# A change to a kernel

A Trainium2 kernel in raw Bass. Each change is traced through the code before it is run; then its result is given, and at the end why.

## The inputs

From the reference program:

~~~python
kernel_name = 'mk_seq_preln_d1_jaxref_r8_e30e4d'
~~~

The reference program's inputs, by name, type and shape:

~~~text
L0_attn_resid_stream: float32 [4, 1024, 128]
L0_attn_attn_mask: int32 [2, 256]
L0_attn_W_q: float32 [16, 128, 64]
L0_attn_W_k: float32 [16, 128, 64]
L0_attn_W_v: float32 [16, 128, 64]
L0_attn_W_o: float32 [16, 64, 128]
L0_attn_b_q: float32 [16, 64]
L0_attn_b_k: float32 [16, 64]
L0_attn_b_v: float32 [16, 64]
L0_attn_b_o: float32 [128]
L0_attn_ln_w: float32 [128]
L0_attn_ln_b: float32 [128]
L0_ffn_enc_W: float32 [128, 256]
L0_ffn_enc_b: float32 [256]
L0_ffn_s2c_W: float32 [256, 64]
L0_ffn_s2c_b: float32 [64]
L0_ffn_rW1: float32 [64, 64]
L0_ffn_rb1: float32 [64]
L0_ffn_rW2: float32 [64, 8]
L0_ffn_rb2: float32 [8]
L0_ffn_We1: float32 [8, 64, 128]
L0_ffn_be1: float32 [8, 128]
L0_ffn_We2: float32 [8, 128, 64]
L0_ffn_be2: float32 [8, 64]
L0_ffn_c2s_W: float32 [64, 256]
L0_ffn_c2s_b: float32 [256]
L0_ffn_dec_W: float32 [256, 128]
L0_ffn_dec_b: float32 [128]
L0_ffn_ln_g: float32 [128]
L0_ffn_ln_b: float32 [128]
~~~

## The kernel

This version passes the check below. Parts that the changes do not touch are left out, as marked.

~~~python
from contextlib import ExitStack
import numpy as np
import concourse.bass as bass
from concourse import mybir
F32 = mybir.dt.float32
F32R = mybir.dt.float32r
ACT = mybir.ActivationFunctionType
ALU = mybir.AluOpType
AXIS_X = mybir.AxisListType.X
P = 128
B, S, D = 4, 1024, 128
NH, DH = 16, 64
HP = NH // 2
STEPS = B * HP
QT = S // P
UNITS = 2 * QT
NT = B * S // P
CH = 512
NC = B * S // CH
TC = CH // P
# ... lines 21 to 23 left out
TR = 32
EPS = 1e-5
GSTEPS = 14
DMA = 16
SPREADS = 2
BIG = 3.0e38
RING = 4
def build_program(nc, a, out):
    with ExitStack() as ctx:
        def sb(name, shape, dt=F32):
            return ctx.enter_context(nc.sbuf_tensor(name, shape, dt))
        def sem(name):
            return ctx.enter_context(nc.semaphore(name))
        X = sb("X", [P, NT, D])
# ... lines 38 to 44 left out
        BV = sb("BV", [P, NH * DH])
        BVT = sb("BVT", [P, HP])
        BO = sb("BO", [P, D])
        BQK = sb("BQK", [P, NH])
        BQKS = sb("BQKS", [P, 2])
        QKSCALE = sb("QKSCALE", [P, 1])
        LNW = sb("LNW", [P, 1])
        LNB = sb("LNB", [P, 1])
        EPST = sb("EPST", [P, 1])
        EPS4 = sb("EPS4", [P, 1])
        WQK, XTB = sb("WQK", [P, 2, P]), sb("XTB", [P, S])
        XW = sb("XW", [P, S])
        WF = sb("WF", [P, S + 2 * P], F32R)
        RAW = sb("RAW", [P, 4, CH])
        QS = sb("QS", [P, 2, S], F32R)
        KHP, KLP = (sb(name, [P, 2, 2, S], F32R) for name in ("KHP", "KLP"))
        KH, KL = ([x[:, i] for i in range(2)] for x in (KHP, KLP))
        V = sb("V", [P, QT, P])
        VR = sb("VR", [P, P // TR, QT, P])
        SSB = [sb(f"SSB{i}", [P, S]) for i in range(2)]
        PRS = sb("PRS", [P, 2 * (1 + 2 + 3 + 4) * P])
        PRL = [sb(f"PRL{i}", [P, S]) for i in range(RING)]
# ... lines 67 to 70 left out
        RSB = sb("RSB", [P, 2, CH])
        OT = sb("OT", [P, CH])
        PTZ = sb("PTZ", [P, QT * 9 * P + 2 * CH + P])
        ZN = [PTZ[:, QT * 9 * P + i * CH:QT * 9 * P + (i + 1) * CH] for i in range(2)]
        def exps_of(n):
            w = (n // 2 + 1) * P
            if n >= UNITS // 2:
                return PRL[n % RING][:, 0:w]
# ... lines 79 to 81 left out
        def turned_of(n):
            t, h = n // 2, n % 2
            w = (t + 1) * P
            r = t if h == 0 else QT - 1 - t
            c0 = r * 9 * P + h * (r + 1) * P
            return PTZ[:, c0:c0 + w]
        def turned_block(h, kt, j, rows):
            key = slice(kt * P + j * TR, kt * P + (j + 1) * TR)
            step = (9 + h) * P
            tiles = PTZ[rows, h * P:h * P + QT * step].rearrange("p (r c) -> p r c", c=step)
# ... lines 92 to 102 stand in the diff
        DECW = XW[:, 512:768].rearrange("p (m d) -> p m d", m=HB)
        C2SW = XW[:, 768:1024]
        wv = WV[:, :, :].rearrange("p h e -> p (h e)")
# ... lines 106 to 111 left out
        ENCB, S2CB, RB1 = BV[:, 0:2], BV[:, 2:3], BV[:, 3:4]
        RW2, RB2, BE1 = BV[:, 8:16], BV[:, 16:24], BV[:, 24:32]
        C2SB, BE2 = BV[:, 32:34], BV[:, 64:128]
        WE1 = WF[:, 0:S].rearrange("p (e h) -> p e h", e=E)
        RW1 = WF[:, S:S + P]
        BE2H, BE2L = WF[:, S + P:S + P + M], WF[:, S + P + M:S + 2 * P]
        SPREAD = KL[0][:, 0, :].rearrange("p (e m) -> p e m", e=E)
        GSTACK = KL[0][:, 1, P:P + CH]
        HIGH = KL[0][:, 0, :]
        HIGH1 = KL[0][:, 1, 0:P]
        ONES = BV[:, 128:256]
        FST = BV[:, 256:256 + 6 * NT].rearrange("p (t c) -> p t c", c=6)
        FMV = BV[:, 448:448 + 2 * NT].rearrange("p (t c) -> p t c", c=2)
        FSD, FRS = BV[:, 512:512 + NT], BV[:, 544:544 + NT]
        CH_ = [KH[0][:, i, 0:CH] for i in range(2)]
        CL_ = [KH[0][:, i, CH:S] for i in range(2)]
        tiled = lambda f: f.rearrange("p (t d) -> p t d", d=P)
        YF, YT = tiled(RAW[:, 0, :]), RAW[:, 1, :]
        ET = [RAW[:, 2 + i, :] for i in range(2)]
        C32, T1 = (V[:, i * TC:(i + 1) * TC, :].rearrange("p t d -> p (t d)") for i in range(2))
        GP = tiled(PRS[:, 0:CH])
        small = lambda i, n=TC * E: PRS[:, CH + i:CH + i + n]
# ... lines 134 to 137 left out
        GR, EQ = (PRS[:, 2 * CH + 256 * i:2 * CH + 256 * i + TC * E * E].rearrange("p (t e f) -> p t e f", e=E, f=E) for i in range(2))
        F = [PTZ[:, i * CH:(i + 1) * CH] for i in range(12)]
        H, GH, O, SMT = F[0:2], F[2:6], F[6], F[7:9]
        DT, DD = tiled(F[10]), tiled(F[11])
        NRM, PRO, OUT = tiled(SSB[0][:, 0:CH]), tiled(SSB[0][:, CH:S]), tiled(SSB[1][:, 0:CH])
        ST2, MV2, SD2, RS2 = (sb("ST2", [P, TC, 6]), sb("MV2", [P, TC, 2]), sb("SD2", [P, TC]), sb("RS2", [P, TC]))
        SP_ = [ctx.enter_context(nc.psum_tensor(f"SPS{i}", [P, S], F32)) for i in range(2)]
# ... lines 145 to 151 stand in the diff
        x_loaded = [sem(f"x_loaded{b}") for b in range(B)]
        scale_set = sem("scale_set")
        mask_step = sem("mask_step")
# ... lines 155 to 161 stand in the diff
        x_staged = [sem(f"x_staged{c}") for c in range(2)]
        keys_spread = [sem(f"keys_spread{c}") for c in range(2)]
        qk_filled = sem("qk_filled"); qk_evac = sem("qk_evac")
        v_filled = sem("v_filled"); v_evac = sem("v_evac")
        q_rounded = sem("q_rounded"); k_rounded = sem("k_rounded"); q_split = sem("q_split"); k_split = sem("k_split")
        s_filled = sem("s_filled"); s_masked = sem("s_masked"); exp_done = sem("exp_done")
# ... lines 168 to 171 left out
        bias_filled = sem("bias_filled"); bias_ready = sem("bias_ready")
# ... lines 173 to 201 left out
        NORM_TILES = (slice(0, QT), slice(QT, NT))
# ... lines 203 to 213 left out
        def stage_x(sp, it, c):
            part = bass.ds(((it // HP) % B) * S + c * CH, CH)
            sp.wait_ge(v_filled, it * 2 + c - 1)
            sp.nop(nofuse=True)
            sp.dma_start(XTB[:, c * CH:(c + 1) * CH], xt_dram[:, part]).then_inc(x_staged[c], DMA)
        def stage(sp, it):
            pair = it % HP
            if not (isinstance(it, int) and it == 0):
                sp.wait_ge(qk_evac, it * 4)
                sp.nop(nofuse=True)
            sp.dma_start(WQK[:, :, 0:DH], a["W_q"][bass.ds(pair * 2, 2), :, :].rearrange("h d e -> d h e")).then_inc(staged, DMA)
            sp.dma_start(WQK[:, :, DH:P], a["W_k"][bass.ds(pair * 2, 2), :, :].rearrange("h d e -> d h e")).then_inc(staged, DMA)
            if not (isinstance(it, int) and it == 0):
                sp.dma_start(BQKS[:, :], BQK[:, bass.ds(pair * 2, 2)]).then_inc(staged, DMA)
        def spread(sp, it, par, c):
            part = slice(c * CH, (c + 1) * CH)
            sp.wait_ge(k_split, it * 4 + 2 * c + 2)
            for x in (KH[par], KL[par]):
                sp.dma_start(x[0:DH, :, part].bitcast(F32), x[DH:P, :, part].bitcast(F32)).then_inc(keys_spread[c], DMA)
        def store_v(sp, it, par):
            sp.wait_ge(v_evac, it * 2 + 2)
            sp.dma_start(v_dram[par], V[:, :, :].rearrange("p t c -> p (t c)")).then_inc(v_stored[par], DMA)
        def spread_v(sp, it, half, par, c):
            sp.wait_ge(v_stored[par], (half + 1) * DMA)
            sp.nop(nofuse=True)
            if not (isinstance(it, int) and it == 0):
                sp.wait_ge(pv_done, (it - 1) * QT + (c + 1) * TC)
# ... lines 241 to 244 left out
        def spread_sums(sp, it):
# ... lines 246 to 249 left out
            for h in range(2):
                sp.dma_start(RSB[h * DH:(h + 1) * DH, :, :], rcp_dram[h].rearrange("g r c -> g (r c)").partition_broadcast(DH)).then_inc(r_spread, DMA)
        @block.sync
        def _(sp):
            x_tiles = a["x"].rearrange("b (t p) d -> p (b t) d", p=P)
            def load_x(b):
                sp.dma_start(X[:, b * QT:(b + 1) * QT, :], x_tiles[:, b * QT:(b + 1) * QT, :]).then_inc(x_loaded[b], DMA)
# ... lines 257 to 259 left out
            sp.dma_start(BQK[0:DH, :], a["b_q"].rearrange("h e -> e h"), allow_slow_non_contiguous=True).then_inc(bqk_loaded, DMA)
            sp.dma_start(BQK[DH:P, :], a["b_k"].rearrange("h e -> e h"), allow_slow_non_contiguous=True).then_inc(bqk_loaded, DMA)
# ... lines 262 to 266 left out
            sp.dma_start(WO[:, :, :], a["W_o"].rearrange("(p h) e d -> (h e) p d", h=2)).then_inc(wo_loaded, DMA)
            sp.dma_start(BO[:, :], a["b_o"].partition_broadcast(P)).then_inc(wo_loaded, DMA)
            sp.dma_start(BVT[:, :], a["b_v"].rearrange("(p h) e -> (h e) p", h=2), allow_slow_non_contiguous=True).then_inc(wo_loaded, DMA)
# ... lines 270 to 287 stand in the diff
                    store_v(sp, 0, 0)
                else:
                    spread_sums(sp, it - 1)
                if last:
                    load_ffn()
                else:
                    stage(sp, it + 2)
# ... lines 295 to 311 stand in the diff
                for dst, src in [(WE1_RAW[r], a["We1"].rearrange("e m h -> m e h")) for r in (slice(0, M), slice(M, P))] + \
                        [(W2, a["We2"].rearrange("e h m -> h e m")), (DECW, a["dec_W"].rearrange("(m p) d -> p m d", p=P)),
                         (C2SW[0:M], a["c2s_W"]), (C2SW[M:P], a["c2s_W"]), (ENCW, a["enc_W"]),
# ... lines 315 to 330 left out
            spread_sums(sp, STEPS - 1)
# ... lines 332 to 336 left out
                store(c)
            sp.wait_ge(stored, NC * DMA)
        def split_q(gp, it, s):
# ... lines 340 to 350 stand in the diff
            h, c = s % 2, s // 2
# ... lines 352 to 360 stand in the diff
            gp.wait_ge(out_copied, it * 2 + g + 1)
            xs = X[:, bass.ds((it // HP) * QT + g * TC, TC), :]
            gp.tensor_tensor(xs, xs, OT[:, :].rearrange("p (t d) -> p t d", d=D), ALU.add).then_inc(out_evac, 1)
        @block.gpsimd
        def _(gp):
# ... lines 366 to 370 left out
            gp.affine_select(out=MASK[:, S - P:S], in_=MASK[:, S - P:S], compare_op=ALU.is_ge, fill=BIG,
# ... lines 372 to 374 left out
            gp.wait_ge(lower_set, 1)
            gp.affine_select(out=LOWER[:, :, :], in_=LOWER[:, :, :], compare_op=ALU.is_gt, fill=0.0,
                             base=0, pattern=[[1, E], [-1, E]], channel_multiplier=0).then_inc(lower_set, 1)
# ... lines 378 to 402 stand in the diff
                if not last:
                    for s in (2, 3):
                        split_q(gp, it + 1, s)
                    gp.wait_ge(q_split, it * 4 + 8)
# ... lines 407 to 412 stand in the diff
                gp.tensor_tensor(YF, X[:, bass.ds(c * TC, TC), :],
                                 FMV[:, bass.ds(c * TC, TC), 0:1].broadcast_to([P, TC, D]), ALU.subtract).then_inc(f_centred, 1)
                gp.wait_ge(f_centred, k + 1)
                gp.tensor_tensor(YF, YF, FRS[:, bass.ds(c * TC, TC)].unsqueeze(2).broadcast_to([P, TC, D]), ALU.mult).then_inc(f_y, 1)
            def finish(c):
                gp.wait_ge(g_y, c + 1)
                gp.tensor_tensor(PRO, NRM, LNG.unsqueeze(1).broadcast_to([P, TC, D]), ALU.mult).then_inc(nrm_free, 1)
                gp.wait_ge(nrm_free, c + 2)
                gp.tensor_tensor(OUT, PRO, LNBB.unsqueeze(1).broadcast_to([P, TC, D]), ALU.add).then_inc(f_shifted, 1)
                gp.wait_ge(f_shifted, c + 1)
                gp.tensor_tensor(OUT, OUT, X[:, bass.ds(c * TC, TC), :], ALU.add).then_inc(f_out, 1)
                gp.wait_ge(stored, (c + 1) * DMA)
            gp.wait_ge(f_weights, 1)
            gp.tensor_tensor(SPREAD[0:2 * LOW], IDENT[0:2 * LOW, 0:E].unsqueeze(2).broadcast_to([2 * LOW, E, P]),
                             IDENT[0:2 * LOW, LOW:LOW + E].unsqueeze(2).broadcast_to([2 * LOW, E, P]), ALU.add).then_inc(f_spread, 1)
# ... lines 428 to 430 left out
            add_out(gp, STEPS - 1, 0)
            add_out(gp, STEPS - 1, 1)
            gp.wait_ge(exp_done, STEPS * UNITS)
# ... lines 434 to 439 left out
                else:
                    finish(c - 1)
            each_chunk(gp, chunk)
# ... lines 443 to 451 stand in the diff
        def side(x, it):
            if isinstance(it, int):
                return x[:, it % 2]
# ... lines 455 to 457 left out
        def pe_qk(pe, it, s, bank):
            h, c = s % 2, s // 2
            pe.matmul(bank, WQK[:, h, :], XTB[:, c * CH:(c + 1) * CH], start=True, stop=True).then_inc(qk_filled, 1)
        def pe_v(pe, it, s, bank):
            for k in range(TC):
                t = s * TC + k
                last = pe.matmul(bank[:, k * P:(k + 1) * P], XTB[:, t * P:(t + 1) * P],
                                 WV[:, bass.ds((it % HP) * 2, 2), :].rearrange("p h e -> p (h e)"), start=True, stop=True)
            last.then_inc(v_filled, 1)
        def pe_scores(pe, it, n):
            t, h = n // 2, n % 2
            w = (t + 1) * P
            q, kh, kl = QS[:, h, t * P:(t + 1) * P], side(KHP, it)[:, h, :], side(KLP, it)[:, h, :]
            for c0 in range(0, w, CH):
                wc = max(min(CH, w - c0), 256)
                pe.matmul(SP_[n % 2][:, c0:c0 + wc], q, kh[:, c0:c0 + wc], start=True, stop=False)
                last = pe.matmul(SP_[n % 2][:, c0:c0 + wc], q, kl[:, c0:c0 + wc], start=False, stop=True)
            last.then_inc(s_filled, 1)
        def pe_values(pe, it, *blocks):
            for kt in blocks:
                if kt == 0:
                    pe.wait_ge(turned, it * UNITS + UNITS)
# ... lines 480 to 482 left out
                for j in range(P // TR):
                    for i in range(P // TR):
                        rows = slice(i * TR, (i + 1) * TR)
                        for h in range(2):
                            last = pe.matmul(ZB[h * DH:(h + 1) * DH, i, kt * TR:QT * TR], VR[rows, j, kt, h * DH:(h + 1) * DH],
                                             turned_block(h, kt, j, rows), start=(kt == 0 and j == 0),
                                             stop=(kt == QT - 1 and j == P // TR - 1))
                last.then_inc(pv_done, 1)
        def pe_out(pe, it, g, bank):
            pe.wait_ge(zn_done, it * 4 + 4)
            for i in range(TC):
                last = pe.matmul(bank[:, i * P:(i + 1) * P], ZN[g][:, i * P:(i + 1) * P],
                                 WO[:, bass.ds(it % HP, 1), :].rearrange("p o d -> p (o d)"), start=True, stop=True)
# ... lines 496 to 502 stand in the diff
        def pe_step(pe, it, first, last):
            def scores(*units):
                for n in units:
                    if n in (0, UNITS // 2):
                        c = n // (UNITS // 2)
                        pe.wait_ge(keys_spread[c], spread_count(it))
                        pe.wait_ge(q_split, it * 4 + 2 * c + 2)
                    wait(pe, s_masked, it * UNITS + n - 1)
                    pe_scores(pe, it, n)
            def qk(s):
                if last:
# ... lines 514 to 532 stand in the diff
            def values(*blocks):
                if first:
                    return
                if blocks[0] == 0:
                    if last:
                        pe.wait_ge(out_copied, it * 2 - 2)
                        pe.wait_ge(v_evac, it * 2 + 2)
                    else:
                        pe.wait_ge(qk_evac, it * 4 + 8)
                pe_values(pe, it - 1, *blocks)
            def out_of(g):
                if not first:
                    pe_out(pe, it - 1, g, TB[g])
# ... lines 546 to 564 stand in the diff
            scores(13)
            values(6, 7)
# ... lines 567 to 605 left out
        def pe_hidden(pe, c, par, e):
            wait(pe, f_relu, c * E + e - 1)
            pe.matmul(TB[e % 2][:, :], WE1[:, e, :], CH_[par], start=True, stop=False)
            pe.matmul(TB[e % 2][:, :], WE1[:, e, :], CL_[par], start=False, stop=True).then_inc(f_h, 1)
# ... lines 610 to 614 left out
        def pe_experts(pe, c, p):
# ... lines 616 to 618 left out
            for e in (2 * p, 2 * p + 1):
                last = pe.matmul(Z[(e % 2) * M:(e % 2 + 1) * M, :], W2[:, e, :], GH[e % 4], start=(p == 0), stop=(e == E - 1))
            if p == E // 2 - 1:
                for be2 in (BE2H, BE2L):
                    last = pe.matmul(Z[0:M, :], be2[0:2 * LOW], GSTACK[0:2 * LOW], start=False, stop=be2 is BE2L)
            last.then_inc(f_w2, 1)
        def pe_c2s(pe, c, m, bank=MB):
            if m == 0:
                pe.wait_ge(f_o, c + 1)
            elif bank is MB:
                pe.wait_ge(f_smt, c * 2 + 1)
            pe.matmul(bank[:, :], C2SW[:, m * P:(m + 1) * P], O, start=True, stop=True).then_inc(f_c2s, 1)
        def pe_decode(pe, c):
            pe.wait_ge(f_smt, c * 2 + 2)
            for k in range(TC):
                for m in range(HB):
                    last = pe.matmul(MB[:, k * P:(k + 1) * P], SMT[m][:, k * P:(k + 1) * P], DECW[:, m, :], start=(m == 0), stop=(m == HB - 1))
            last.then_inc(f_dec, 1)
        @block.tensor
        def _(pe):
            pe.wait_ge(pool_const, 1)
            turn_norm(pe, 0)
# ... lines 641 to 657 stand in the diff
            pe_step(pe, STEPS - 1, False, True)
            it = STEPS - 1
            pe.wait_ge(s_masked, STEPS * UNITS)
            pe.wait_ge(f_weights, 7)
            pe.matmul(GB[0][:, 0:D], ONES, DECW[:, 0, :], start=True, stop=False)
            pe.matmul(GB[0][:, 0:D], ONES, DECW[:, 1, :], start=False, stop=True)
            pe.matmul(GB[0][:, D:D + 8], S2CW[:, 0, :], ONES[:, 0:8], start=True, stop=False)
            pe.matmul(GB[0][:, D:D + 8], S2CW[:, 1, :], ONES[:, 0:8], start=False, stop=True).then_inc(f_sums, 1)
            pe_norm_turn(pe, 0)
            pe.wait_ge(out_copied, STEPS * 2 - 2)
# ... lines 668 to 676 left out
            pe_out(pe, it, 0, Z)
            pe_out(pe, it, 1, MB)
            pe.wait_ge(f_biases, 2)
            def chunk(c, par, first, last):
# ... lines 681 to 687 left out
                if first:
                    pe.wait_ge(f_spread, 1)
                    pe.wait_ge(out_copied, STEPS * 2)
# ... lines 691 to 720 left out
            each_chunk(pe, chunk)
            pe_c2s(pe, NC - 1, 0)
# ... lines 723 to 731 stand in the diff
            v.transpose(turned_of(n), exps_of(n)).then_inc(turned, 1)
        def dve_reciprocal(v, it, par):
            v.wait_ge(exp_done, it * UNITS + UNITS)
            sums = RCP[:, :, :].rearrange("p g (t s) -> p g t s", t=TC)[:, :, :, 0:2]
            v.reciprocal(sums, L[:, par * UNITS:(par + 1) * UNITS].rearrange("p (g t h) -> p g t h", g=2, h=2)).then_inc(rcp_done, 1)
            v.wait_ge(rcp_done, it + 2)
            v.transpose(RT[:, :, :].rearrange("p g c -> p (g c)"), RCP[:, :, :].rearrange("p g c -> p (g c)")).then_inc(rcp_turned, 1)
        def dve_zn(v, it, k):
            g, banks = k % 2, slice(2 - k // 2 * 2, 4 - k // 2 * 2)
            v.wait_ge(pv_done, it * QT + QT)
            v.wait_ge(r_spread, it * (2 * DMA) + 2 * DMA)
            v.nop(nofuse=True)
            v.tensor_tensor(ZN[g].rearrange("p (t i r) -> p i t r", i=P // TR, r=TR)[:, banks],
                            ZB[:, banks, g * P:(g + 1) * P].rearrange("p i (t r) -> p i t r", r=TR),
                            RSB[:, g, :].rearrange("p (i t r) -> p i t r", t=TC, r=TR)[:, banks], ALU.mult).then_inc(zn_done, 1)
        def dve_bias(v):
            v.wait_ge(bias_filled, 1)
            v.tensor_tensor(BO[:, :], BO[:, :], TB[0][:, 0:D], ALU.add).then_inc(bias_ready, 1)
        def dve_prepare(v, n):
            if n == 0:
                v.wait_ge(f_high, 2)
                v.tensor_tensor(WF[M:P, 0:S], XTB[M:P, :], HIGH[M:P].bitcast(F32), ALU.subtract).then_inc(f_weights, 1)
            if n == 1:
                v.wait_ge(f_high, 4)
                v.tensor_tensor(RW1[M:P], RW1_RAW[M:P], HIGH1[M:P].bitcast(F32), ALU.subtract).then_inc(f_weights, 1)
                v.tensor_copy(BE2H[0:2 * LOW], BE2[0:2 * LOW]).then_inc(f_high, 1)
                v.wait_ge(f_high, 5)
                v.tensor_tensor(BE2L[0:2 * LOW], BE2[0:2 * LOW], BE2H[0:2 * LOW].bitcast(F32), ALU.subtract).then_inc(f_weights, 1)
                for w in (ENCB, C2SB, S2CW, DECW):
                    v.tensor_scalar(w, w, 0.5, None, ALU.mult).then_inc(f_weights, 1)
        def dve_biases(v):
            v.wait_ge(f_sums, 1)
            v.tensor_tensor(DECB, DECB, GB[0][:, 0:D], ALU.add).then_inc(f_biases, 1)
            v.tensor_tensor(S2CB, S2CB, GB[0][:, D:D + 1], ALU.add).then_inc(f_biases, 1)
        def f_norm_stats(v, tiles):
            for t in tiles:
                v.bn_stats(FST[:, t, :], X[:, t, :]).then_inc(f_stats, 1)
            for t in tiles:
                v.wait_ge(f_stats, t + 1)
                v.bn_aggr(FMV[:, t, :], FST[:, t, :]).then_inc(f_aggr, 1)
        def f_norm_scale(v, i):
            v.wait_ge(f_sd, i + 1)
            v.reciprocal(FRS[:, FNORM[i]], FSD[:, FNORM[i]]).then_inc(f_rs, 1)
        def dve_mask(v, it, par, n):
            w = (n // 2 + 1) * P
            v.wait_ge(s_filled, it * UNITS + n + 1)
            wait(v, exp_done, it * UNITS + n - 1)
# ... lines 779 to 784 stand in the diff
            def turn(*units):
                for n in units:
# ... lines 787 to 790 left out
            def stats(n):
                if last:
                    if n == 1:
                        v.wait_ge(out_evac, (STEPS - HP) * 2 + 1)
# ... lines 795 to 797 left out
                    dve_reciprocal(v, it - 1, 1 - par)
            def zn(k):
# ... lines 800 to 816 stand in the diff
            stats(2)
            turn(0, 1)
            stats(3)
            mask(7)
            mask(8)
            turn(2, 3)
            stats(4)
            mask(9)
            mask(10)
            turn(4, 5)
            stats(5)
            mask(11)
            turn(6, 7)
            mask(12)
# ... lines 831 to 850 left out
        def gates_1(v, c):
            v.wait_ge(f_lg, c + 1)
            s = c * GSTEPS
            v.tensor_tensor(LG, per(A1[:, 0:TC * E]), RB2.unsqueeze(1).broadcast_to([P, TC, E]), ALU.add).then_inc(gate_step, 1)
# ... lines 855 to 857 left out
            v.tensor_tensor(LM, LG, MX.unsqueeze(2).broadcast_to([P, TC, E]), ALU.subtract).then_inc(gate_step, 1)
        def gates_2(v, c, beside):
# ... lines 860 to 863 left out
            def step(op, n):
                op.then_inc(gate_step, 1)
                if n in beside:
                    beside[n]()
                v.wait_ge(gate_step, s + n)
# ... lines 869 to 881 left out
            v.tensor_tensor(twice(GP), G1.unsqueeze(2).broadcast_to([P, TC, 2, E]),
                            RG.unsqueeze(2).unsqueeze(3).broadcast_to([P, TC, 2, E]), ALU.mult).then_inc(f_gates, 1)
        def dve_gates_low(v, c):
            low = slice(LOW, 2 * LOW)
            v.wait_ge(f_ghigh, c + 1)
            v.tensor_tensor(GSTACK[low], GB[0][low], GSTACK[low].bitcast(F32), ALU.subtract).then_inc(f_glow, 1)
        def dve_low(v, c, par):
            v.wait_ge(f_c32, c * 2 + 2)
            v.tensor_tensor(CL_[par], C32, CH_[par].bitcast(F32), ALU.subtract).then_inc(f_cl, 1)
        def dve_gate(v, c, e):
# ... lines 892 to 894 left out
            v.tensor_tensor(GH[e % 4], H[e % 2], GB[e % 2], ALU.mult).then_inc(f_gh, 1)
        def dve_decoded(v, c):
            v.wait_ge(f_dec, c + 1)
            v.tensor_tensor(DD, tiled(MB[:, :]), DECB.unsqueeze(1).broadcast_to([P, TC, D]), ALU.add).then_inc(f_d, 1)
        def dve_out_stats(v, c):
            v.wait_ge(f_dt, c + 1)
            for k in range(TC):
                v.bn_stats(ST2[:, k, :], DT[:, k, :]).then_inc(g_stats, 1)
            for k in range(TC):
                v.wait_ge(g_stats, c * TC + k + 1)
                v.nop(nofuse=True)
                v.bn_aggr(MV2[:, k, :], ST2[:, k, :]).then_inc(g_aggr, 1)
        def dve_out_norm(v, c):
            v.wait_ge(g_sd, c + 1)
            v.reciprocal(RS2[:, :], SD2[:, :]).then_inc(g_rs, 1)
            v.wait_ge(g_rs, c + 1)
            v.wait_ge(nrm_free, c + 1)
            for k in range(TC):
                last = v.tensor_scalar(NRM[:, k, :], DT[:, k, :], MV2[:, k, 0:1], RS2[:, k:k + 1], ALU.subtract, ALU.mult)
            last.then_inc(g_y, 1)
        @block.vector
        def _(v):
            v.memset(QKSCALE[0:DH, :], -(DH ** -0.5)).then_inc(scale_set, 1)
            v.memset(QKSCALE[DH:P, :], 1.0).then_inc(scale_set, 1)
# ... lines 919 to 962 stand in the diff
                dve_turn(v, it, n)
            dve_reciprocal(v, it, 1)
# ... lines 965 to 971 left out
            def chunk(c, par, first, last):
# ... lines 973 to 981 left out
                if first:
                    v.wait_ge(out_evac, STEPS * 2 + 1)
# ... lines 984 to 1000 left out
        def norm_out(act, b):
            for r in range(2):
                act.wait_ge(xt_turned, 2 * b + r + 1)
                act.activation(XST[b][:, r * CH:(r + 1) * CH], NB[b][r], ACT.Identity,
                               bias=LNB[:, 0:1], scale=LNW[:, 0:1]).then_inc(xt_ready, 1)
        def act_qk(act, it, s, bias, bank):
            h, c = s % 2, s // 2
            act.wait_ge(qk_filled, it * 4 + s + 1)
            if not (isinstance(it, int) and it == 0):
                act.wait_ge(q_split, (it - 1) * 4 + s + 1)
                act.wait_ge(k_split, (it - 1) * 4 + s + 1)
                act.nop(nofuse=True)
            act.activation(RAW[:, s, :], bank, ACT.Identity, bias=bias[:, h:h + 1], scale=QKSCALE[:, 0:1]).then_inc(qk_evac, 1)
        def weight_halves(act, r):
            act.wait_ge(f_loaded, FFN_LOADS * DMA)
            raw, high, stack = ((XTB[:, :], HIGH, WF[:, 0:S]), (RW1_RAW, HIGH1, RW1))[r // 2]
            if r % 2 == 0:
                act.activation(high, raw, ACT.Copy).then_inc(f_high, 1)
            else:
                act.activation(stack[0:M], raw[0:M], ACT.Copy).then_inc(f_high, 1)
        def f_deviations(act, i):
            act.wait_ge(f_aggr, FNORM[i].stop)
            act.activation(FSD[:, FNORM[i]], FMV[:, FNORM[i], 1], ACT.Sqrt, bias=EPST[:, 0:1]).then_inc(f_sd, 1)
        def act_exp(act, it, par, n):
            w = (n // 2 + 1) * P
            col = par * UNITS + n
            act.wait_ge(s_masked, it * UNITS + n + 1)
            wait(act, turned, it * UNITS + (n + 1 - RING if n >= UNITS // 2 + RING else n + 1 + RING - UNITS if n >= UNITS // 2 else n + 1 - UNITS))
            act.activation(exps_of(n), SSB[n % 2][:, 0:w], ACT.Exp, bias=NM[:, col:col + 1], scale=-1.0,
                           accum_out=L[:, col:col + 1]).then_inc(exp_done, 1)
        def act_v(act, it, s, bank):
            act.wait_ge(v_filled, it * 2 + s + 1)
            act.activation(V[:, s * TC:(s + 1) * TC, :], bank.rearrange("p (t d) -> p t d", d=P), ACT.Copy).then_inc(v_evac, 1)
# ... lines 1034 to 1037 left out
        def act_step(act, it, half, par, first, last):
            def exps_to(n0, n1):
                for n in range(n0, n1):
                    act_exp(act, it, par, n)
            def qk(s):
                if not last:
                    act_qk(act, it + 1, s, BQKS, ZB[:, (s + 2) % 4, :])
            def out_of(g):
                if not first:
                    act_out(act, it - 1, g, TB[g])
            def v_of(s):
                if not last:
                    if s == 0:
                        act.wait_ge(v_stored[par], (half + 1) * DMA)
                    act_v(act, it + 1, s, ZB[:, 2 + s, :])
# ... lines 1053 to 1069 stand in the diff
            v_of(0)
            if last:
                weight_halves(act, 3)
            exps_to(13, 14)
# ... lines 1074 to 1077 left out
            exps_to(14, 15)
            out_of(1)
            exps_to(15, 16)
        @block.scalar
        def _(act):
            act.wait_ge(scale_set, 4)
            act.activation(NSD2[:, 0:1], EPST[:, 0:1], ACT.Sqrt).then_inc(ln_sd, 1)
            def norm_deviations(i, t):
                act.wait_ge(ln_aggr, t.stop)
                act.activation(NSD[:, t], NMV[:, t, 1], ACT.Sqrt, bias=EPST[:, 0:1]).then_inc(ln_sd, 1)
                act.wait_ge(ln_step, i * 5 + 3)
                act.activation(NSD2[:, t], NVAR[:, t], ACT.Sqrt, bias=EPST[:, 0:1]).then_inc(ln_sd, 1)
            norm_deviations(0, NORM_TILES[0])
            act.wait_ge(ln_loaded, 2 * DMA)
# ... lines 1092 to 1108 stand in the diff
            def turn_of(k):
                act.wait_ge(f_turned, k + 1)
                act.activation(YT, A0, ACT.Copy).then_inc(f_yt, 1)
            def encoded(c):
                for m, bank in ((0, A1), (1, A0)):
                    act.wait_ge(f_enc, c * 2 + m + 1)
                    act.activation(ET[m], bank, ACT.Tanh, bias=ENCB[:, m:m + 1], scale=0.5).then_inc(f_et, 1)
            def cont(c, par):
                act.wait_ge(f_s2c, c + 1)
                wait(act, f_cl, c)
                act.activation(C32, A1, ACT.Identity, bias=S2CB).then_inc(f_c32, 1)
                act.activation(CH_[par], A1, ACT.Identity, bias=S2CB).then_inc(f_c32, 1)
            def routed(c):
                act.wait_ge(f_r1, c + 1)
                act.activation(T1, A0, ACT.Tanh, bias=RB1).then_inc(f_t1, 1)
# ... lines 1124 to 1129 left out
            def hidden(c, e):
                act.wait_ge(f_h, c * E + e + 1)
                wait(act, f_gh, c * E + e - 1)
                act.activation(H[e % 2], TB[e % 2][:, :], ACT.Relu, bias=BE1[:, e:e + 1]).then_inc(f_relu, 1)
            def experts(c):
                act.wait_ge(f_w2, c * 4 + 4)
                act.activation(O, Z[:, :], ACT.Copy).then_inc(f_o, 1)
            def out_hidden(c, m, bank=MB):
                act.wait_ge(f_c2s, c * 2 + m + 1)
                act.activation(SMT[m], bank[:, :], ACT.Tanh, bias=C2SB[:, m:m + 1], scale=0.5).then_inc(f_smt, 1)
            def decoded(c):
                act.wait_ge(f_d, c + 1)
                act.activation(DT, DD, ACT.Tanh, scale=0.5).then_inc(f_dt, 1)
            def out_deviation(c):
                act.wait_ge(g_aggr, (c + 1) * TC)
                act.activation(SD2[:, :], MV2[:, :, 1], ACT.Sqrt, bias=EPS4[:, 0:1]).then_inc(g_sd, 1)
# ... lines 1146 to 1212 left out
~~~

## The check

Each version is built for the chip and then run in the instruction-level simulator with its race detector on. The run must end, and the outputs must be finite and agree with the reference within bounds. A version can fail by a data race, a semaphore race, a deadlock, NaN or inf, wrong values, a read of memory that it has not written, or a refusal by the build. The simulator fills memory that was never written with NaN and refuses most reads of bytes that still belong to an earlier tile. The race detector takes semaphore waits and drains, with what follows from them, as order. Queue order serves between TensorE's matmuls and transposes, except in the row-tile case below; on another engine it does not order a compute instruction's write after an earlier compute instruction's read, whatever the distance. It also counts as data races, when nothing orders them, two engines on one PSUM bank and 32-partition quadrant, reads included; two matmuls from different row tiles of one tiling mode into one bank and quadrant; and two Pool instructions in which different Q7 cores both read or both write the same 16 partitions, the cores being counted from each operand's start partition. A wait on an engine's compute instruction covers its earlier compute instructions. Most reads of SBUF or PSUM bytes last written under another tensor's name are refused, padding included.

## Change 1, to the kernel above

~~~diff
--- before.py
+++ after.py
@@ -92,11 +92,11 @@
             if h == 0:
                 return tiles[:, kt:QT, key]
             return tiles[:, 0:QT - kt, key][:, ::-1, :]
-        NST = PRL[3][:, 0:6 * NT].rearrange("p (t c) -> p t c", c=6)
-        NMV = PRL[3][:, 6 * NT:8 * NT].rearrange("p (t c) -> p t c", c=2)
-        NSD, NRS, NVAR, NSD2, NRS2, NSCALE = (PRL[3][:, (8 + i) * NT:(9 + i) * NT] for i in range(6))
-        NY = [t[:, :].rearrange("p (t d) -> p t d", d=D) for t in (SSB[0], SSB[1], SSB[0], PRL[2])]
-        XST = [XTB[:, :]] + [PTZ[:, i * S:(i + 1) * S] for i in range(B - 1)]
+        NST = BV[:, 0:6 * NT].rearrange("p (t c) -> p t c", c=6)
+        NMV = BV[:, 6 * NT:8 * NT].rearrange("p (t c) -> p t c", c=2)
+        NSD, NRS, NVAR, NSD2, NRS2, NSCALE = (BV[:, (8 + i) * NT:(9 + i) * NT] for i in range(6))
+        NY = [t.rearrange("p (t d) -> p t d", d=D) for t in (SSB[0][:, :], XW[:, :], PRL[3][:, :], RSB[:, :, :].rearrange("p g c -> p (g c)"))]
+        XST = [XTB[:, :], turned_of(UNITS - 2), turned_of(UNITS - 1), PTZ[:, QT * 9 * P:QT * 9 * P + 2 * CH]]
         LOWER = sb("LOWER", [P, E, E])
         WE1_RAW = XTB[:, :].rearrange("p (e h) -> p e h", e=E)
         W2 = XW[:, 0:E * M].rearrange("p (e m) -> p e m", e=E)
@@ -145,7 +145,8 @@
         ZB = ctx.enter_context(nc.psum_tensor("ZB", [P, P // TR, CH], F32))
         TB, Z, MB = [ZB[:, 0, :], ZB[:, 1, :]], ZB[:, 2, :], ZB[:, 3, :]
         NB = [(SP_[0][:, 0:CH], SP_[0][:, CH:S]), (SP_[1][:, 0:CH], SP_[1][:, CH:S])]
-        NB += [NB[0], (TB[0], TB[1])]
+        NB = [NB[0], (TB[0], TB[1]), (Z, MB), (TB[0], TB[1])]
+        QKB = [MB, Z, SP_[1][:, 0:CH], SP_[1][:, CH:S]]
         GB = [SP_[0][:, 0:CH], SP_[0][:, CH:S]]
         A0, A1 = SP_[1][:, 0:CH], SP_[1][:, CH:S]
         wv_loaded = sem("wv_loaded"); wo_loaded = sem("wo_loaded"); bqk_loaded = sem("bqk_loaded")
@@ -155,7 +156,7 @@
         pool_const = sem("pool_const")
         ln_loaded = sem("ln_loaded")
         ln_stats = sem("ln_stats"); ln_aggr = sem("ln_aggr"); ln_sd = sem("ln_sd"); ln_step = sem("ln_step")
-        ln_y = sem("ln_y")
+        ln_y = sem("ln_y"); ln_centred = sem("ln_centred"); ln_y3 = sem("ln_y3")
         xt_turned = sem("xt_turned"); xt_ready = sem("xt_ready"); bo_added = sem("bo_added")
         xt_stored = [sem(f"xt_stored{b}") for b in range(B)]
         staged = sem("staged")
@@ -270,18 +271,11 @@
             def store_xt(b):
                 sp.wait_ge(xt_ready, 2 * b + 2)
                 sp.dma_start(xt_dram[:, b * S:(b + 1) * S], XST[b]).then_inc(xt_stored[b], DMA)
-            store_xt(0)
-            sp.wait_ge(xt_stored[0], DMA)
+            spread(sp, 0, 0, 0)
             sp.wait_ge(pool_const, 3)
             stage(sp, 1)
-            for c in range(2):
-                spread(sp, 0, 0, c)
-            for c in range(2):
-                stage_x(sp, 1, c)
-            for b in range(1, B):
-                store_xt(b)
-            for b in range(1, B):
-                sp.wait_ge(xt_stored[b], DMA)
+            spread(sp, 0, 0, 1)
+            store_xt(0)
             def body(it, half, par, first, last):
                 nhalf = half + 1 if par else half
                 if first:
@@ -295,17 +289,24 @@
                     spread(sp, it + 1, 1 - par, 0)
                     spread(sp, it + 1, 1 - par, 1)
                 spread_v(sp, it, half, par, 0)
+                if first:
+                    for b in range(1, B):
+                        store_xt(b)
+                    sp.wait_ge(xt_stored[0], DMA)
                 if not last:
                     stage_x(sp, it + 2, 0)
                     stage_x(sp, it + 2, 1)
                 spread_v(sp, it, half, par, 1)
                 if not last:
                     store_v(sp, it + 1, 1 - par)
+                if first:
+                    for b in range(1, B):
+                        sp.wait_ge(xt_stored[b], DMA)
             def load_ffn():
                 sp.wait_ge(v_filled, STEPS * 2)
                 sp.wait_ge(staged, staged_count(STEPS))
                 for c in range(2):
-                    sp.wait_ge(x_staged[c], STEPS * DMA)
+                    sp.wait_ge(x_staged[c], (STEPS - 1) * DMA)
                 sp.wait_ge(zeroed, 1)
                 col = lambda x: x.rearrange("(o p) -> p o", o=1)
                 n = 0
@@ -340,11 +341,11 @@
             h, c = s % 2, s // 2
             part = slice(c * CH, (c + 1) * CH)
             q, high = RAW[0:DH, s, :], QS[0:DH, h, part]
+            gp.wait_ge(qk_evac, it * 4 + s + 1)
             if not (isinstance(it, int) and it == 0):
-                gp.wait_ge(qk_evac, it * 4 + s + 1)
                 gp.wait_ge(s_filled, (it - 1) * UNITS + UNITS // 2 + c * (UNITS // 2))
-                gp.nop(nofuse=True)
-                gp.tensor_copy(high, q).then_inc(q_rounded, 1)
+            gp.nop(nofuse=True)
+            gp.tensor_copy(high, q).then_inc(q_rounded, 1)
             gp.wait_ge(q_rounded, it * 4 + s + 1)
             gp.tensor_tensor(QS[DH:P, h, part], q, high.bitcast(F32), ALU.subtract).then_inc(q_split, 1)
         def split_k(gp, it, par, s):
@@ -352,9 +353,8 @@
             part = slice(c * CH, (c + 1) * CH)
             k, high = RAW[DH:P, s, :], KH[par][DH:P, h, part]
             gp.wait_ge(qk_evac, it * 4 + s + 1)
-            if not (isinstance(it, int) and it == 0):
-                gp.nop(nofuse=True)
-                gp.tensor_copy(high, k).then_inc(k_rounded, 1)
+            gp.nop(nofuse=True)
+            gp.tensor_copy(high, k).then_inc(k_rounded, 1)
             gp.wait_ge(k_rounded, it * 4 + s + 1)
             gp.tensor_tensor(KL[par][DH:P, h, part], k, high.bitcast(F32), ALU.subtract).then_inc(k_split, 1)
         def add_out(gp, it, g):
@@ -378,25 +378,32 @@
             gp.wait_ge(bqk_loaded, 2 * DMA)
             gp.wait_ge(scale_set, 4)
             gp.tensor_scalar(BQK[:, :], BQK[:, :], QKSCALE[:, 0:1], None, ALU.mult).then_inc(pool_const, 1)
-            for s in range(4):
+            for s in (0, 1):
+                split_q(gp, 0, s)
+            gp.wait_ge(k_split, 2)
+            for s in (2, 3):
                 split_k(gp, 0, 0, s)
+            for s in (2, 3):
                 split_q(gp, 0, s)
+            gp.wait_ge(q_split, 4)
+            gp.wait_ge(x_loaded[B - 1], DMA)
+            gp.wait_ge(ln_step, 10)
+            t = slice((B - 1) * QT, B * QT)
+            gp.tensor_tensor(NY[B - 1], X[:, t, :], NMV[:, t, 0:1].broadcast_to([P, QT, D]), ALU.subtract).then_inc(ln_centred, 1)
+            gp.wait_ge(ln_centred, 1)
+            gp.tensor_tensor(NY[B - 1], NY[B - 1], NSCALE[:, t].unsqueeze(2).broadcast_to([P, QT, D]), ALU.mult).then_inc(ln_y3, 1)
+            gp.wait_ge(ln_y3, 1)
             def body(it, half, par, first, last):
                 if not last:
                     if not first:
                         gp.wait_ge(s_filled, it * UNITS)
                     for s in range(4):
+                        if first and s == 2:
+                            gp.wait_ge(s_filled, UNITS // 2 + 1)
                         split_k(gp, it + 1, 1 - par, s)
                     for s in (0, 1):
                         split_q(gp, it + 1, s)
                     gp.wait_ge(q_split, it * 4 + 6)
-                if first:
-                    gp.wait_ge(bias_ready, 1)
-                    for b in range(B):
-                        gp.wait_ge(ln_y, 2 * b + 2)
-                        gp.tensor_tensor(X[:, b * QT:(b + 1) * QT, :], X[:, b * QT:(b + 1) * QT, :],
-                                         BO[:, :].unsqueeze(1).broadcast_to([P, QT, D]), ALU.add).then_inc(bo_added, 1)
-                    gp.wait_ge(bo_added, B)
                 if not first:
                     add_out(gp, it - 1, 0)
                     gp.wait_ge(out_evac, it * 2)
@@ -407,6 +414,16 @@
                 if not first:
                     add_out(gp, it - 1, 1)
                     gp.wait_ge(out_evac, it * 2 + 1)
+                if first:
+                    gp.wait_ge(bias_ready, 1)
+                    for b in range(B):
+                        if b < B - 1:
+                            gp.wait_ge(ln_y, 2 * b + 2)
+                        else:
+                            gp.wait_ge(ln_y3, 1)
+                        gp.tensor_tensor(X[:, b * QT:(b + 1) * QT, :], X[:, b * QT:(b + 1) * QT, :],
+                                         BO[:, :].unsqueeze(1).broadcast_to([P, QT, D]), ALU.add).then_inc(bo_added, 1)
+                    gp.wait_ge(bo_added, B)
             each_step(gp, body)
             def norm_in(c, k):
                 wait(gp, f_turned, k)
@@ -443,9 +460,10 @@
             finish(NC - 1)
         def turn_norm(pe, b):
             for r in range(2):
-                pe.wait_ge(ln_y, 2 * b + r + 1)
-                if b == 2:
-                    pe.wait_ge(xt_ready, r + 1)
+                if b < B - 1:
+                    pe.wait_ge(ln_y, 2 * b + r + 1)
+                else:
+                    pe.wait_ge(ln_y3, 1)
                 for k in range(TC):
                     last = pe.transpose(NB[b][r][:, k * P:(k + 1) * P], NY[b][:, r * TC + k, :], IDENT[:, :])
                 last.then_inc(xt_turned, 1)
@@ -496,7 +514,7 @@
             last.then_inc(out_filled, 1)
         def pe_bias(pe):
             pe.wait_ge(wo_loaded, 3 * DMA)
-            pe.wait_ge(qk_evac, 8)
+            pe.wait_ge(xt_ready, 2 * B)
             for p in range(HP):
                 last = pe.matmul(TB[0][:, 0:D], BVT[:, p:p + 1].broadcast_to([P, P]), WO[:, p, :], start=(p == 0), stop=(p == HP - 1))
             last.then_inc(bias_filled, 1)
@@ -514,19 +532,21 @@
                     return
                 if s == 0:
                     pe.wait_ge(staged, staged_count(it + 1))
-                    pe.wait_ge(x_staged[0], (it + 1) * DMA)
+                    if not first:
+                        pe.wait_ge(x_staged[0], it * DMA)
                     pe.wait_ge(v_evac, it * 2 + 2)
                 if s == 2:
-                    pe.wait_ge(x_staged[1], (it + 1) * DMA)
+                    if not first:
+                        pe.wait_ge(x_staged[1], it * DMA)
                     wait(pe, out_copied, it * 2 - 2)
                     if first:
-                        pe.wait_ge(xt_ready, 2 * B)
+                        pe.wait_ge(v_evac, 2)
                 pe_qk(pe, it + 1, s, ZB[:, (s + 2) % 4, :])
             def v_of(s):
                 if last:
                     return
                 if first:
-                    pe.wait_ge(qk_evac, 8)
+                    pe.wait_ge(xt_ready, 6)
                 else:
                     pe.wait_ge(zn_done, it * 4 - 2)
                 pe_v(pe, it + 1, s, ZB[:, 2 + s, :])
@@ -546,19 +566,24 @@
             scores(0)
             qk(0)
             qk(1)
-            if first:
-                pe.wait_ge(v_evac, 2)
-                turn_norm(pe, B - 1)
             qk(2)
             scores(1)
             qk(3)
             scores(2, 3, 4)
             values(0)
             scores(5, 6)
+            if first:
+                pe.wait_ge(qk_evac, 8)
+                turn_norm(pe, 1)
             values(1)
             scores(7, 8)
+            if first:
+                turn_norm(pe, 2)
             values(2)
             scores(9, 10)
+            if first:
+                pe.wait_ge(xt_ready, 4)
+                turn_norm(pe, 3)
             values(3)
             scores(11, 12)
             values(4, 5)
@@ -641,17 +666,11 @@
             pe.wait_ge(staged, staged_count(0))
             for s in range(4):
                 pe.wait_ge(xt_ready, 1 + s // 2)
-                if s >= 2:
-                    pe.wait_ge(k_rounded, s - 1)
-                pe_qk(pe, 0, s, (MB, Z)[s % 2])
-            turn_norm(pe, 1)
-            turn_norm(pe, 2)
+                pe_qk(pe, 0, s, QKB[s])
             pe.wait_ge(wv_loaded, DMA)
             pe_v(pe, 0, 0, TB[0])
             pe_v(pe, 0, 1, TB[1])
             pe.wait_ge(qk_evac, 4)
-            pe.wait_ge(k_rounded, 4)
-            pe.wait_ge(xt_ready, 2 * B - 2)
             pe_step(pe, 0, True, False)
             with pe.Fori(0, STEPS - 2) as j:
                 pe_step(pe, j + 1, False, False)
@@ -723,9 +742,6 @@
             pe_c2s(pe, NC - 1, 1, A0)
             pe_decode(pe, NC - 1)
         def dve_turn(v, it, n, after=False):
-            if isinstance(it, int) and it == 0 and n == 0:
-                for b in range(1, B):
-                    v.wait_ge(xt_stored[b], DMA)
             v.wait_ge(exp_done, it * UNITS + n + 1)
             if n % 2 == 0 and after:
                 v.wait_ge(pv_done, (it - 1) * QT + n // 2 + 1)
@@ -779,6 +795,30 @@
             v.nop(nofuse=True)
             v.tensor_tensor_reduce(out=SSB[n % 2][:, 0:w], in0=SP_[n % 2][:, 0:w], in1=MASK[:, S - w:S], scale=1.0, scalar=BIG,
                                    op0=ALU.add, op1=ALU.min, accum_out=NM[:, par * UNITS + n:par * UNITS + n + 1]).then_inc(s_masked, 1)
+        def norm_stats(v, b):
+            v.wait_ge(x_loaded[b], DMA)
+            for k in range(b * QT, (b + 1) * QT):
+                v.bn_stats(NST[:, k, :], X[:, k, :]).then_inc(ln_stats, 1)
+            for k in range(b * QT, (b + 1) * QT):
+                v.wait_ge(ln_stats, k + 1)
+                v.bn_aggr(NMV[:, k, :], NST[:, k, :]).then_inc(ln_aggr, 1)
+        def norm_scale(v, i, t):
+            def step(op, n):
+                op.then_inc(ln_step, 1)
+                v.wait_ge(ln_step, i * 5 + n)
+            v.wait_ge(ln_sd, 2 * i + 2)
+            step(v.reciprocal(NRS[:, t], NSD[:, t]), 1)
+            step(v.tensor_tensor(NVAR[:, t], NMV[:, t, 1], NRS[:, t], ALU.mult), 2)
+            v.tensor_tensor(NVAR[:, t], NVAR[:, t], NRS[:, t], ALU.mult).then_inc(ln_step, 1)
+            v.wait_ge(ln_sd, 2 * i + 3)
+            step(v.reciprocal(NRS2[:, t], NSD2[:, t]), 4)
+            step(v.tensor_tensor(NSCALE[:, t], NRS[:, t], NRS2[:, t], ALU.mult), 5)
+        def norm_apply(v, b):
+            for k in range(QT):
+                t = b * QT + k
+                op = v.tensor_scalar(NY[b][:, k, :], X[:, t, :], NMV[:, t, 0:1], NSCALE[:, t:t + 1], ALU.subtract, ALU.mult)
+                if k % TC == TC - 1:
+                    op.then_inc(ln_y, 1)
         def dve_step(v, it, half, par, first, last):
             def mask(n):
                 dve_mask(v, it, par, n)
@@ -800,17 +840,24 @@
                 if not first:
                     dve_zn(v, it - 1, k)
             mask(0)
+            if first:
+                mask(1)
+                norm_scale(v, 1, NORM_TILES[1])
+                norm_apply(v, 1)
             if last:
                 v.memset(BV[:, 0:P], 0.0).then_inc(zeroed, 1)
                 v.memset(ONES, 1.0).then_inc(zeroed, 1)
             turn_back(13)
             turn_back(14)
-            mask(1)
+            if not first:
+                mask(1)
             mask(2)
             turn_back(15)
             back()
             mask(3)
             mask(4)
+            if first:
+                norm_apply(v, 2)
             stats(1)
             mask(5)
             mask(6)
@@ -919,44 +966,24 @@
             v.memset(EPST[:, :], EPS).then_inc(scale_set, 1)
             v.memset(EPS4[:, :], 4 * EPS).then_inc(scale_set, 1)
             v.memset(RCP[:, :, :], 1.0).then_inc(rcp_done, 1)
-            def norm_stats(b):
-                v.wait_ge(x_loaded[b], DMA)
-                for k in range(b * QT, (b + 1) * QT):
-                    v.bn_stats(NST[:, k, :], X[:, k, :]).then_inc(ln_stats, 1)
-                for k in range(b * QT, (b + 1) * QT):
-                    v.wait_ge(ln_stats, k + 1)
-                    v.bn_aggr(NMV[:, k, :], NST[:, k, :]).then_inc(ln_aggr, 1)
-            def norm_scale(i, t):
-                def step(op, n):
-                    op.then_inc(ln_step, 1)
-                    v.wait_ge(ln_step, i * 5 + n)
-                v.wait_ge(ln_sd, 2 * i + 2)
-                step(v.reciprocal(NRS[:, t], NSD[:, t]), 1)
-                step(v.tensor_tensor(NVAR[:, t], NMV[:, t, 1], NRS[:, t], ALU.mult), 2)
-                v.tensor_tensor(NVAR[:, t], NVAR[:, t], NRS[:, t], ALU.mult).then_inc(ln_step, 1)
-                v.wait_ge(ln_sd, 2 * i + 3)
-                step(v.reciprocal(NRS2[:, t], NSD2[:, t]), 4)
-                step(v.tensor_tensor(NSCALE[:, t], NRS[:, t], NRS2[:, t], ALU.mult), 5)
-            def norm_apply(b):
-                if b == 2:
-                    v.wait_ge(xt_turned, 2)
-                for k in range(QT):
-                    t = b * QT + k
-                    op = v.tensor_scalar(NY[b][:, k, :], X[:, t, :], NMV[:, t, 0:1], NSCALE[:, t:t + 1], ALU.subtract, ALU.mult)
-                    if k % TC == TC - 1:
-                        op.then_inc(ln_y, 1)
-            norm_stats(0)
-            norm_scale(0, NORM_TILES[0])
-            norm_apply(0)
-            for b in range(1, B):
-                norm_stats(b)
-            norm_scale(1, NORM_TILES[1])
-            norm_apply(1)
-            norm_apply(2)
-            norm_apply(3)
+            norm_stats(v, 0)
+            norm_scale(v, 0, NORM_TILES[0])
+            norm_apply(v, 0)
+            norm_stats(v, 1)
+            for s in range(2):
+                k, high = RAW[DH:P, s, :], KH[0][DH:P, s, 0:CH]
+                v.wait_ge(qk_evac, s + 1)
+                v.tensor_copy(high, k).then_inc(k_rounded, 1)
+                v.wait_ge(k_rounded, s + 1)
+                v.tensor_tensor(KL[0][DH:P, s, 0:CH], k, high.bitcast(F32), ALU.subtract).then_inc(k_split, 1)
+            norm_stats(v, 2)
+            norm_stats(v, 3)
             v.wait_ge(pool_const, 2)
             def body(it, half, par, first, last):
                 dve_step(v, it, half, par, first, last)
+                if first:
+                    for b in range(1, B):
+                        v.wait_ge(xt_stored[b], DMA)
             each_step(v, body)
             it = STEPS - 1
             for n in range(UNITS - 3, UNITS):
@@ -1053,17 +1080,22 @@
             qk(0)
             exps_to(0, 1)
             qk(1)
-            if first:
-                norm_out(act, B - 1)
             qk(2)
             qk(3)
-            exps_to(1, 9)
+            exps_to(1, 7)
+            if first:
+                norm_out(act, 1)
+            exps_to(7, 9)
+            if first:
+                norm_out(act, 2)
             if last:
                 weight_halves(act, 0)
             exps_to(9, 10)
             if last:
                 weight_halves(act, 1)
             exps_to(10, 11)
+            if first:
+                norm_out(act, 3)
             if last:
                 weight_halves(act, 2)
             exps_to(11, 13)
@@ -1092,17 +1124,10 @@
             norm_out(act, 0)
             act.wait_ge(pool_const, 3)
             for s in range(4):
-                act_qk(act, 0, s, BQK, (MB, Z)[s % 2])
-                part = slice(s // 2 * CH, (s // 2 + 1) * CH)
-                for rows, x, rounded in ((slice(0, DH), QS, q_rounded), (slice(DH, P), KH[0], k_rounded)):
-                    act.activation(x[rows, s % 2, part], (MB, Z)[s % 2][rows, :], ACT.Identity,
-                                   bias=BQK[rows, s % 2:s % 2 + 1], scale=QKSCALE[rows, 0:1]).then_inc(rounded, 1)
-                if s == 1:
-                    norm_deviations(1, NORM_TILES[1])
-            norm_out(act, 1)
-            norm_out(act, 2)
+                act_qk(act, 0, s, BQK, QKB[s])
             act_v(act, 0, 0, TB[0])
             act_v(act, 0, 1, TB[1])
+            norm_deviations(1, NORM_TILES[1])
             def body(it, half, par, first, last):
                 act_step(act, it, half, par, first, last)
             each_step(act, body)
~~~

### Trace

1. The hunks, in order.
- Norm statistics move from PRL[3] to BV. NY becomes SSB[0], XW, PRL[3], RSB. XST[1..3] become `turned_of(14)`, `turned_of(15)` and the ZN area of PTZ.
- NB becomes SP_[0], (TB0,TB1), (Z,MB), (TB0,TB1). The new QKB is MB, Z, SP_[1] low, SP_[1] high.
- New semaphores `ln_centred`, `ln_y3`.
- SP prologue: the `xt_stored[0]` wait and `stage_x(sp, 1, c)` go; `store_xt(0)` comes last; stores 1..3 move into the first body. `x_staged` counts drop by one DMA.
- Pool: `split_q` and `split_k` copy at it=0 as well; Pool normalises batch 3; the BO add moves later; a new `s_filled` wait.
- PE: `turn_norm` 1 and 2 move into step 0, and 3 moves later in it; the `k_rounded` waits go; `pe_bias` and `v_of` wait on `xt_ready`.
- DVE: the norm helpers move; DVE splits k for s=0,1; the `xt_stored` waits move to the end of the first body.
- ACT: the q/k rounding activations go; `norm_out` 1..3 and `norm_deviations(1)` move.

2. Counts. `x_staged[c]` is first raised by `stage_x(sp, 2, c)` in body 0. `qk` of step it computes iteration it+1 and waits `it * DMA`: step 1 waits 16, met by that DMA. The last staging is in body 30, total 31 = `(STEPS - 1)`. Iteration 1 has `1 // HP` = 0, so batch 0, which XTB already holds from `norm_out(act, 0)`. `ln_y`: three `norm_apply`, 2 each, total 6; the highest wait is 2·2+2 = 6. `ln_step` 10 is the last step of `norm_scale(v, 1, ...)`. `ln_sd`: 1, then 2,3, then 4,5; i=1 waits 4 and 5. All agree.

3. Prologue banks. `pe_qk` fills MB, Z, SP_[1] low, SP_[1] high with no reuse, so the dropped `k_rounded` waits guard nothing there. `scores(0)` writes SP_[0] after `xt_ready` ≥ 2; `scores(1)` writes SP_[1] after `pe.wait_ge(qk_evac, 4)`. `qk(0)`, `qk(1)` write Z, MB after the same wait; `qk(2)` writes TB0 after `v_evac` 2. Closed.

4. `k_split` and `k_rounded` now come from two engines. DVE gives 1,2. Pool's `split_k(2)` stands behind `gp.wait_ge(k_split, 2)`, so 3,4 follow. `spread(sp, 0, 0, 0)` waits 2, `spread(sp, 0, 0, 1)` waits 4; each value has one possible source. `q_rounded` is Pool only. The DVE pair uses RAW[64:128] and KH[0][64:128], the same start partition, and a DVE write to an F32R tile also stands in `dve_prepare`. No semaphore race here.

5. Pool against Pool: the check counts cores from each operand's start partition. `split_q` reads RAW[0:64] with cores 0..3 and writes QS[64:128]; `split_k` reads RAW[64:128], also counted from its own start. `split_k(2)` follows `split_q(0,1)` on different RAW slots and tensors. The batch-3 pair is fenced by `q_split` 4, `ln_centred` 1 and `ln_y3` 1. No two unordered Pool instructions share bytes.

6. Step 0 banks. `turn_norm(pe, 1)` writes TB0, TB1 after `pe.wait_ge(qk_evac, 8)`, which covers ACT's reads of `qk(2)`, `qk(3)`. `turn_norm(pe, 2)` writes Z, MB under the same wait. `turn_norm(pe, 3)` rewrites TB0, TB1 after `xt_ready` 4, the end of `norm_out(act, 1)`. `v_of` writes Z, MB after `xt_ready` 6, the end of `norm_out(act, 2)`; `pe_bias` writes TB0 after 8. Each reuse has its wait.

7. Is there a cycle? DVE: `mask(1)`, then `norm_scale` needs `ln_sd` 4,5, given by ACT before its body, needing `ln_aggr` 32 (DVE prologue) and `ln_step` 8. ACT's `act_v` needs `pe_v` of the prologue only. `scores(1)` sits behind `qk(0..2)` on PE, which wait `v_evac` 2, given before `norm_deviations(1)`, and `staged`; `qk` has no wait on ACT's body. ACT's `qk(0)` waits `q_split`/`k_split` ≥ 1, from prologues. Pool enters its body after `ln_step` 10; of `q_split` and `k_split`, ACT's `qk(0..3)` of iteration 1 wait only values ≤ 4. Pool's `s_filled` 9 is `scores(8)`, behind `turn_norm(pe, 1)` needing `ln_y` 4, given early. `scores(8)` waits `keys_spread[1]` and `q_split` 4 of iteration 0. `norm_out(act, 1)` comes after exp 6, `turn_norm(1)` after `scores(6)`; `norm_out(2)` after exp 8; `norm_out(3)` after exp 10, with `ln_y3` early. No cycle in the printed lines.

8. SP body 0: `store_xt(1..3)` wait `xt_ready` 4, 6, 8, reached without SP once the spreads are out. `stage_x(sp, 2, c)` reads batch 0 of `xt_dram` and overwrites XTB, both after `sp.wait_ge(xt_stored[0], DMA)`; it also waits `v_filled` 2·2+c−1 = 3, 4. Batches 1..3 are read from iteration 8, after the waits at the end of body 0. The load of WV and the first `stage` are in lines left out.

9. XST in PTZ. `turned_of(14)`: t=7, h=0, r=7, columns 8064..9088. `turned_of(15)`: r=0, c0=128, columns 128..1152. XST[3]: 9216..10240. Do earlier turns overlap? n=0: 0..128. n=12: r=6, 6912..7808. n=1: r=7, c0 = 8064+8·128 = 9088, to 9216. n=13: r=1, 1152+256 = 1408 on. None overlaps. Units 14, 15 are turned in step 1 (`turn_back(14)`, `turn_back(15)`; the tail turns 13..15), and `dve_zn` skips the first step, so all three overwrites come after DVE's new `xt_stored` waits at the end of body 0. Every read is of PTZ bytes written under PTZ.

10. NY[2] = PRL[3]. Exps use PRL[n % 4] for n ≥ 8, so n=11 writes PRL[3]. Is PE's read in `turn_norm(pe, 2)` ordered before it? `act_exp` 11 waits `s_masked` 12, behind `s_filled` 12, a later PE instruction, and ACT has passed `xt_turned` 6 in `norm_out(act, 2)`. Ordered twice.

11. NY[0] = SSB[0] is rewritten by `mask(0)` after `s_filled` 1, later on PE than `turn_norm(0)`. NY[3] = RSB is rewritten by `spread_sums(sp, 0)` in body 1, after SP passed `xt_ready` 8. NY[1] = XW and the BV statistics are rewritten only from the last step on, far down chains through `ln_y`, `ln_y3` and `v_filled`. BV columns 0..448 of 1024 are used; the printed loads put b_v in BVT, not BV.

12. The BO add rewrites X after `ln_y` 2b+2 or `ln_y3`. Batch 3 was read by DVE's `bn_stats`, covered by `ln_step` 10. Pool reads NSCALE[24:32] and NMV after that same wait. DVE's first step does not touch X otherwise.

13. RAW reuse: `act_qk` of iteration 1, slot s, waits `q_split` and `k_split` ≥ s+1, now covering DVE's reads for s=0,1. QS rewrite at iteration 1 waits `s_filled` 8 and 16; chunk 0 holds t<4, units 0..7. KH[1] has no earlier reader.

14. Weighing. No fault follows from the printed lines. The riskiest new access is ACT's writing of XST[1..3] into live PTZ, closed by the disjoint ranges of step 9 and `v.wait_ge(xt_stored[b], DMA)`. A race through lines left out remains possible. The version is expected to pass.

Verdict before the run: it passes the check (chance of passing: 71 in 100).

### Result

The version passed the check. It also gave the right result on a Trainium2 chip.

## Why change 1 passed

A near version failed with a data race:

~~~text
RaceCondition: Serialization hazard (Pool instruction with Q7 core 0 writing SBUF partitions 64-79 then Pool instruction with Q7 core 4 writing SBUF partitions 64-79): the earlier instruction is Pool instruction #25 and engine Pool is only synchronized with Pool instructions through #24 when the current instruction issues; two Q7 cores both reading, or both writing, the same 16 SBUF partitions at the same time can corrupt data and hang the Pool engine (seen on trn2 hardware). Make the Pool engine wait for the earlier instruction's completion before it issues the current one.
Earlier instruction:
[cut]
~~~

From that version to this one:

~~~diff
--- before.py
+++ after.py
@@ -386,4 +386,5 @@
             for s in (2, 3):
                 split_q(gp, 0, s)
+            gp.wait_ge(q_split, 4)
             gp.wait_ge(x_loaded[B - 1], DMA)
             gp.wait_ge(ln_step, 10)
@@ -392,5 +393,5 @@
             gp.wait_ge(ln_centred, 1)
             gp.tensor_tensor(NY[B - 1], NY[B - 1], NSCALE[:, t].unsqueeze(2).broadcast_to([P, QT, D]), ALU.mult).then_inc(ln_y3, 1)
-            gp.wait_ge(q_split, 4)
+            gp.wait_ge(ln_y3, 1)
             def body(it, half, par, first, last):
                 if not last:
@@ -398,4 +399,6 @@
                         gp.wait_ge(s_filled, it * UNITS)
                     for s in range(4):
+                        if first and s == 2:
+                            gp.wait_ge(s_filled, UNITS // 2 + 1)
                         split_k(gp, it + 1, 1 - par, s)
                     for s in (0, 1):
~~~

The weak place is Pool's new prologue, where 64-partition splits meet 128-partition instructions. The deciding rule comes from the check and the message: counting cores from the operand's start partition, two cores must not write the same 16 partitions unordered, even in different tensors.

The subtract in `split_q` writes `QS[DH:P, h, part]`, so core 0 takes partitions 64-79. The new `gp.tensor_tensor(NY[B - 1], X[:, t, :], ...)` spans 128 partitions, so core 4 takes 64-79. The near version had only the `x_loaded` and `ln_step` waits between them. Instruction #25 is likely the last `split_q` subtract, with `q_rounded` covering #24. `gp.wait_ge(q_split, 4)` closes this.

`gp.wait_ge(ln_y3, 1)` closes the reverse pair: the 128-partition multiply, then the `split_k` copy into `KH[par][DH:P, h, part]` (the near version lacked it too, but its message reports the other pair). In the original kernel, `gp.wait_ge(q_split, it * 4 + 6)` stood between the splits and the BO add. The third added wait, `gp.wait_ge(s_filled, UNITS // 2 + 1)`, comes after both pairs and has no part in the reported fault; it holds `split_k` for s=2 until `scores(8)` has passed its `keys_spread[1]` wait.

The Trainium skill's "GPSIMD Engine Reference" agrees that consecutive Pool instructions do not fence the cores. The near version on a chip: not run.

The trace in hindsight. Step 5 decided it by naming the fences `q_split` 4, `ln_centred` 1 and `ln_y3` 1. It closed on "share bytes", while the rule concerns partitions and cores; the core 0 against core 4 clash on 64-79 was never worked out. Step 14 ranked the PTZ staging as riskiest, but the near version broke at the Pool fence. The counts of steps 2, 8, 9, 11 and 13 recount correctly. Step 9 (when units 14 and 15 are turned), step 11 (other users of XW, BV and RSB) and step 12 (other DVE access to X) rested partly on left-out lines. The pass settles those and step 14's doubt about a race there.

To carry over. When a change puts a 128-partition Pool instruction next to one whose operand starts at partition 64, work out which core takes each 16 partitions in both. Look for a wait on the earlier instruction in each direction, even when the tensors differ.
